# A change to a kernel

A Trainium2 kernel in raw Bass. Each change is traced through the code before it is run; then its result is given, and at the end why.

## The inputs

From the reference program:

~~~python
kernel_name = 'mk_gnn_resnorm_d4_gnn_r32_8f9b25'
~~~

The reference program's inputs, by name, type and shape:

~~~text
x: float32 [50000, 128]
src: int32 [25000]
dst: int32 [25000]
edge_attr_16: float32 [25000, 16]
L0_gnn_W_neigh: float32 [256, 128]
L0_gnn_b_neigh: float32 [128]
L1_gnn_W1: float32 [128, 128]
L1_gnn_W2: float32 [128, 128]
L2_gnn_Wl: float32 [512, 128]
L2_gnn_bl: float32 [512]
L2_gnn_Wr: float32 [512, 128]
L2_gnn_br: float32 [512]
L2_gnn_We: float32 [512, 16]
L2_gnn_att: float32 [4, 128]
L2_gnn_conv_bias: float32 [128]
L2_gnn_g1: float32 [128]
L2_gnn_beta1: float32 [128]
L2_gnn_W1: float32 [256, 128]
L2_gnn_b1: float32 [256]
L2_gnn_W2: float32 [128, 256]
L2_gnn_b2: float32 [128]
L2_gnn_g2: float32 [128]
L2_gnn_beta2: float32 [128]
L3_gnn_W1: float32 [128, 128]
L3_gnn_att_src1: float32 [2, 64]
L3_gnn_att_dst1: float32 [2, 64]
L3_gnn_b1: float32 [128]
L3_gnn_Wsk1: float32 [128, 128]
L3_gnn_bsk1: float32 [128]
L3_gnn_W2: float32 [128, 128]
L3_gnn_att_src2: float32 [2, 64]
L3_gnn_att_dst2: float32 [2, 64]
L3_gnn_b2: float32 [128]
L3_gnn_Wsk2: float32 [128, 128]
L3_gnn_bsk2: float32 [128]
~~~

## The kernel

This version passes the check below. Parts that the changes do not touch are left out, as marked.

~~~python
from contextlib import ExitStack
import numpy as np
import concourse.bass as bass
from concourse import mybir
F32, I32, F16, BF16, U16 = mybir.dt.float32, mybir.dt.int32, mybir.dt.float16, mybir.dt.bfloat16, mybir.dt.uint16
ALU, ACT, AX = mybir.AluOpType, mybir.ActivationFunctionType, mybir.AxisListType
P = 128
D = 128
NODES, EDGES = 50000, 25000
GB = 4
BLOCK = P * GB
SLOT = 6
NB = -(-NODES // BLOCK)
# ... lines 14 to 16 left out
J = TURN * -(-EDGES // (P * TURN))
EPAD = P * J
TURNS = J // TURN
ROW = D + 4
HEADS, HD = 4, 4 * D
# ... lines 22 to 26 left out
BIG = 1.0e30
# ... lines 28 to 36 left out
EQ = EPAD // TILE
EV, FED = 4, 10
# ... lines 39 to 44 left out
    def __init__(self, nc, name, freed=""):
        self.nc, self.name, self.stack, self.sems = nc, name, ExitStack(), []
        self.freed_names, self.freed = freed.split(), []
# ... lines 48 to 54 left out
    def sb(self, name, shape, dt=F32):
        return self.stack.enter_context(self.nc.sbuf_tensor(f"{self.name}_{name}", shape, dt))
    def ps(self, name, shape, dt=F32):
        return self.stack.enter_context(self.nc.psum_tensor(f"{self.name}_{name}", shape, dt))
    def sem(self, name):
        s = self.nc.alloc_semaphore(f"{self.name}_{name}")
        self.sems.append(s)
        return s
# ... lines 63 to 71 left out
def slot_sems(ph, name, slots=SLOT):
    sems = Slots(ph.sem(f"{name}{s}") for s in range(slots))
    if name in ph.freed_names:
        sems.base = 1
        ph.freed.append(sems)
    return sems
def order_sem(ph, name, per_turn=1):
# ... lines 79 to 84 left out
def done(engine, sems, turn, s, per_turn=1):
    if sems.order:
        engine.wait_ge(sems[s], (turn * SLOT + s + 1) * per_turn + sems.base)
        return
    engine.wait_ge(sems[s], (turn + 1) * per_turn + sems.base)
def free(engine, sems, turn, s, per_turn=1):
    if sems.order:
        assert sems.base == SLOT * per_turn
        engine.wait_ge(sems[s], (turn * SLOT + s + 1) * per_turn)
        return
    assert sems.base == 1
    engine.wait_ge(sems[s], turn * per_turn + 1)
def bank_free(engine, sems, turn, s, per_turn=1, banks=1):
    n = (turn * SLOT + s + 1 - banks if sems.order else turn + (s - banks) // SLOT + 1) * per_turn + sems.base
    if not isinstance(n, int) or n > 0:
        engine.wait_ge(sems[(s - banks) % SLOT], n)
# ... lines 101 to 108 left out
    def sb(name, shape, dt=F32):
        return stack.enter_context(nc.sbuf_tensor(name, shape, dt))
    keep.ident, keep.ones = sb("ident", [P, P]), sb("ones", [P, P])
    keep.ident_h, keep.ones_h = sb("ident_h", [P, P], F16), sb("ones_h", [P, P], F16)
    keep.tri_h, keep.iota_h = sb("tri_h", [P, P], F16), sb("iota_h", [P, LOW], F16)
    keep.ones_b, keep.ident_b = sb("ones_b", [P, P], BF16), sb("ident_b", [P, P], BF16)
    keep.eps, keep.minus_half, keep.minus_one = (sb(n, [P, GB]) for n in ("eps", "minus_half", "minus_one"))
    keep.node_of, keep.from_one, keep.chunk_no = sb("node_of", [P, TILE]), sb("from_one", [P, STEPS]), sb("chunk_no", [P, 2])
# ... lines 117 to 150 left out
    with Phase(nc, name, freed="written") as ph:
# ... lines 152 to 181 left out
            def _(sp):
                pass_on(sp, scattered, written)
            @block.scalar
            def _(act):
                ph.free_slots(act)
# ... lines 187 to 284 left out
        def _(sp):
            keys = (dst, src) if attr is not None else (src, dst)
            for i, a in enumerate(keys):
                sp.dma_start(ends[:, i, :], a.rearrange("(p j) -> p j", p=P)).then_inc(ends_in, 16)
            if attr is not None:
                sp.dma_start(pay[:, :, 2:2 + ATT_IN], attr.rearrange("(p j) a -> p j a", p=P)).then_inc(loaded, 16)
        @block.gpsimd
        def _(pool):
            pool.wait_ge(ends_in, 32)
            pool.tensor_copy(pay[:, :, 0], ends[:, 0, :]).then_inc(loaded, 1)
            pool.tensor_copy(pay[:, :, 1], ends[:, 1, :]).then_inc(loaded, 1)
# ... lines 296 to 300 left out
        def _(sp):
            sp.dma_start(pay[:, :, :], rows.rearrange("(p j) w -> p j w", p=P)).then_inc(loaded, 16)
# ... lines 303 to 315 left out
    def sb(n, shape, dt=F32):
        return stack.enter_context(nc.sbuf_tensor(f"{name}_{n}", shape, dt))
# ... lines 318 to 335 left out
        after, before = ph.sb("after", [P, 1]), ph.sb("before", [P, 1])
# ... lines 337 to 344 left out
        with nc.Block() as block, nc.allow_non_contiguous_dma(reason="one word of an edge's payload"):
            @block.sync
            def _(sp):
                sp.dma_start(pay[:, :, :], view).then_inc(loaded, 16)
                sp.wait_ge(preset, 2)
                sp.dma_start(after[0:P - 1, :], view[1:P, 0, 0:1]).then_inc(loaded, 16)
                sp.dma_start(before[1:P, :], view[0:P - 1, J - 1, 0:1]).then_inc(loaded, 16)
            @block.scalar
            def _(act):
                if full:
                    act.wait_ge(loaded, 48)
                    act.activation(e.att[:, :, :], pay[:, :, 2:WD], ACT.Copy)
# ... lines 357 to 403 left out
            def _(pe):
                pe.wait_ge(diag_ready, 2)
                pe.matmul(spread[:, :, :], keep.ones[:, :], diag[:, :, :], start=True, stop=True).then_inc(spread_done, 1)
# ... lines 407 to 447 left out
        self.engine, self.sem, self.first, self.n = engine, sem, first, 0
# ... lines 449 to 452 left out
    def wait(self, place):
        self.engine.wait_ge(self.sem, self.first + place)
# ... lines 455 to 468 left out
        weighed, added, summed = ph.sem("weighed"), ph.sem("added"), ph.sem("summed")
# ... lines 470 to 512 left out
            def _(pe):
                pe.wait_ge(summed, groups)
                pe.matmul(carry_ps[:, 0:D], e.carry[:, :], rows[:, J - 1, 0:D], start=True, stop=True).then_inc(carried, 1)
def edge_sum(nc, keep, name, e, agg, prepare):
    out_width = agg.shape[1]
    with Phase(nc, name, freed="written") as ph:
# ... lines 519 to 527 left out
            def _(act):
                ph.free_slots(act)
            @block.sync
            def _(sp):
                pass_on(sp, scattered, written)
# ... lines 533 to 572 left out
            def _(pe):
                pe.wait_ge(summed, TURNS * SLOTS)
                pe.matmul(carry_ps[:, 0:D], e.carry[:, :], msg[:, SLOTS - 1, GC - 1, 0:D], start=True, stop=True)\
                    .then_inc(carried, 1)
def walk_tables(nc, keep, name, rows, words, stack):
    e = Edges()
    def sb(n, shape, dt=F32):
        return stack.enter_context(nc.sbuf_tensor(f"{name}_{n}", shape, dt))
# ... lines 581 to 586 left out
        first, starts, seen = ph.sb("first", [EQ, 2]), ph.sb("starts", [EQ, 2]), ph.sb("seen", [EQ, 2])
# ... lines 588 to 597 left out
            def _(sp):
                sp.dma_start(pay[:, :, :], rows.rearrange("(q r) w -> q r w", q=EQ)).then_inc(loaded, 16)
            @block.scalar
            def _(act):
                act.wait_ge(turned, 1)
                act.activation(e.other_i[:, :].rearrange("p (q h) -> p h q", h=2), other_ps[:, :, 0:EQ], ACT.Copy)
# ... lines 604 to 669 left out
        stored = [ph.sem(f"stored{k}") for k in range(EV)]
# ... lines 671 to 687 left out
            def _(dve):
                start.prepare(dve, rows)
                with dve.Fori(0, BATCHES // HOTS) as turn:
                    for s in range(HOTS):
                        dve.wait_ge(steps_done, turn * (HOTS * STEPB) + (s + 1) * STEPB)
                        for k in range(STEPB):
                            ins = dve.tensor_scalar(hot[:, s, k, :], keep.node_of[:, :],
                                                    e.krel[:, bass.ds(turn * (HOTS * STEPB) + s * STEPB + k, 1)], None, ALU.is_equal)
                        ins.then_inc(hot_ready, 1)
# ... lines 697 to 776 left out
        self.own = own
# ... lines 778 to 803 left out
    steps = (HEADS - 1) * GC
    def __init__(self, keep, xt, wl, bl_parts, alpha):
        self.keep, self.xt, self.wl, self.bl_parts, self.alpha = keep, xt, wl, bl_parts, alpha
# ... lines 807 to 810 left out
        self.xl_ready, self.used, self.first_head = ph.sem("xl_ready"), ph.sem("used"), ph.sem("first_head")
# ... lines 812 to 833 left out
        def _(pe):
            def product(turn, c):
                s, k = c // GC, c % GC
                if k == 0:
                    pe.wait_ge(copied, turn * SLOTS + s + 1)
                after(pe, self.used, turn, c, GC, TURN)
                pe.matmul(self.xl_ps[k][:, :], xg[:, s % 2, k, :], self.wl[:, :], start=True, stop=False)
                pe.matmul(self.xl_ps[k][:, :], self.keep.ones_b[0:3, :], self.bl_parts[0:3, :],
                          start=False, stop=True).then_inc(self.xl_ready, 1)
            pipeline(pe, (0, product), per_turn=TURN, total=J)
# ... lines 844 to 865 left out
GAT_HEADS, GAT_D = 2, D // 2
# ... lines 867 to 870 left out
class Steps:
    def __init__(self, engine, sem, turn, per_turn):
        self.engine, self.sem, self.first, self.per_turn, self.n = engine, sem, turn * per_turn, per_turn, 0
    def __call__(self, ins):
        ins.then_inc(self.sem, 1)
        self.n += 1
    def wait(self):
        self.engine.wait_ge(self.sem, self.first + self.n)
LN_EPS = 1e-05
BANKS, YBANKS = 2, 3
# ... lines 881 to 883 left out
        used = sp.snap(turn + 1)
# ... lines 885 to 890 left out
def norm_sums(dve, aside, r, stats, mv, done):
    for g in range(GB):
        ins = dve.bn_stats(stats[:, g, :], r[:, g, :])
    aside(ins)
    aside.wait()
    dve.sem_inc(aside.sem, 1)
    aside.n += 1
    for g in range(GB):
        ins = dve.bn_aggr(mv[:, g, :], stats[:, g, :])
    ins.then_inc(done, 1)
NORM_STEPS = 2
# ... lines 902 to 914 left out
def norm_act(act, r, rstd, shift, out):
    for g in range(GB):
        ins = act.activation(out[:, g, 0:D], r[:, g, :], ACT.Identity, bias=shift[:, g:g + 1], scale=rstd[:, g:g + 1])
    return ins
def norm_apply(dve, r, mv, rstd, out):
    for g in range(GB):
        ins = dve.tensor_scalar(out[:, g, 0:D], r[:, g, :], mv[:, g, 0:1], rstd[:, g:g + 1], ALU.subtract, ALU.mult)
# ... lines 922 to 926 left out
    most = max(lag for lag, _ in stages)
    first = most // per_turn + 1
# ... lines 929 to 933 left out
    for turn in range(first):
# ... lines 935 to 937 left out
    for turn in range(total // per_turn, -(-(total + most) // per_turn)):
# ... lines 939 to 943 left out
        xs, ag = ph.sb("xs", [P, SLOT, GB, D]), ph.sb("ag", [P, SLOT, GB, ROW])
        shift, q, part = ph.sb("shift", [P, SLOT, GB]), ph.sb("q", [P, SLOT, 2, GB]), ph.sb("part", [P, SLOT, GB])
# ... lines 946 to 950 left out
        stats, mv, rstd = ph.sb("stats", [P, SLOT, GB, 6]), ph.sb("mv", [P, SLOT, GB, 2]), ph.sb("rstd", [P, SLOT, GB])
# ... lines 952 to 956 left out
        weights, added = ph.sem("weights"), slot_sems(ph, "added")
        x_in, ag_in = slot_sems(ph, "x_in"), slot_sems(ph, "ag_in")
        stored = slot_sems(ph, "stored")
        turned, moved, y_ready, x1_ready, steps = (
            slot_sems(ph, "turned"), slot_sems(ph, "moved"), slot_sems(ph, "y_ready"), slot_sems(ph, "x1_ready"), ph.sem("steps"))
        sums_ready, rstd_ready, cleared, norm_step = (
            slot_sems(ph, "sums_ready"), slot_sems(ph, "rstd_ready"), ph.sem("cleared"), ph.sem("norm_step"))
# ... lines 964 to 1087 left out
def node_gcn(nc, keep, y1, agg, w, beta, x2):
    with Phase(nc, "n1", freed="xp_ready turned y_ready sums_ready stored out_ready") as ph:
        w1, w2, wm, mix_t = ph.sb("w1", [P, D]), ph.sb("w2", [P, D]), ph.sb("wm", [P, D]), ph.sb("mix_t", [P, D])
        near = ph.sb("near", [P, D])
        ys, ag = ph.sb("ys", [P, SLOT, GB, ROW]), ph.sb("ag", [P, SLOT, GB, D])
        xp, xt = ph.sb("xp", [P, SLOT, GB, D]), ph.sb("xt", [P, SLOT, GB, P])
        o = ph.sb("o", [P, SLOT, GB, D])
        stats, mv, rstd = ph.sb("stats", [P, SLOT, GB, 6]), ph.sb("mv", [P, SLOT, GB, 2]), ph.sb("rstd", [P, SLOT, GB])
        shift = ph.sb("shift", [P, SLOT, GB])
# ... lines 1097 to 1099 left out
        y_in, ag_in, stored = slot_sems(ph, "y_in"), slot_sems(ph, "ag_in"), slot_sems(ph, "stored")
        xp_ready, turned, moved, y_ready, out_ready = (
            slot_sems(ph, n) for n in ("xp_ready", "turned", "moved", "y_ready", "out_ready"))
        sums_ready, rstd_ready, pool_step, steps = slot_sems(ph, "sums_ready"), slot_sems(ph, "rstd_ready"), ph.sem("pool_step"), ph.sem("steps")
        with nc.Block() as block:
            @block.sync
            def _(sp):
                for to, of in zip((w1, w2), w):
                    sp.dma_start(to[:, :], of).then_inc(weights, 16)
                def load(turn, s, used):
                    sp.wait_ge(sums_ready[s], used)
                    sp.dma_start(ys[:, s], block_rows(y1, turn, s)).then_inc(y_in[s], 16)
                    sp.wait_ge(xp_ready[s], used)
                    sp.dma_start(ag[:, s], block_rows(agg, turn, s)).then_inc(ag_in[s], 16)
                every_block(sp, load)
            @block.gpsimd
            def _(pool):
                def deviation(turn, s):
                    st = Steps(pool, pool_step, turn * SLOT + s, 2)
                    done(pool, sums_ready, turn, s)
                    st(pool.tensor_tensor(rstd[:, s, :], mv[:, s, :, 1], keep.minus_half[:, :], ALU.pow))
                    st.wait()
                    st(pool.tensor_tensor(shift[:, s, :], mv[:, s, :, 0], rstd[:, s, :], ALU.mult))
                    st.wait()
                    pool.tensor_tensor(shift[:, s, :], shift[:, s, :], keep.minus_one[:, :], ALU.mult).then_inc(rstd_ready[s], 1)
                pipeline(pool, (4, deviation))
            @block.tensor
            def _(pe):
                pe.wait_ge(w_ready, 1)
                pe.transpose(t_ps[0][:, 0, :], w1[:, :], keep.ident[:, :]).then_inc(w_turned, 1)
# ... lines 1130 to 1148 left out
            def _(act):
                ph.free_slots(act)
                def apply(turn, s):
                    done(act, rstd_ready, turn, s)
                    free(act, stored, turn, s, 16)
                    norm_act(act, y_ps[s % YBANKS], rstd[:, s], shift[:, s], o[:, s]).then_inc(out_ready[s], 1)
# ... lines 1155 to 1158 left out
                def store(turn, s):
                    done(act, out_ready, turn, s)
                    act.dma_start(block_rows(x2, turn, s), o[:, s]).then_inc(stored[s], 16)
# ... lines 1162 to 1165 left out
            def _(dve):
# ... lines 1167 to 1185 left out
                def sums(turn, s):
# ... lines 1187 to 1192 left out
                    st.wait()
                    dve.sem_inc(steps, 1)
# ... lines 1195 to 1197 left out
                    st.wait()
                    dve.scalar_tensor_tensor(mv[:, s, :, 1], ys[:, s, :, D], LN_EPS, mv[:, s, :, 1], ALU.mult, ALU.add)\
                        .then_inc(sums_ready[s], 1)
# ... lines 1201 to 1209 left out
def gatv2_weights(nc, keep, stack, w):
    g = Keep()
    def sb(name, shape, dt=F32):
        return stack.enter_context(nc.sbuf_tensor(f"gat2_{name}", shape, dt))
    g.wl, g.wr, g.att = sb("wl", [P, HD]), sb("wr", [P, HD]), sb("att", [P, HD])
    g.edge, g.bl_parts = sb("edge", [PARTS_IN, HD], BF16), sb("bl_parts", [3, HD], BF16)
    with Phase(nc, "g2w") as ph:
# ... lines 1217 to 1222 left out
        with nc.Block() as block:
            @block.sync
            def _(sp):
                sp.dma_start(both[0:1, 0, :], w["bl"].unsqueeze(0)).then_inc(loaded, 16)
                sp.dma_start(both[0:1, 1, :], w["br"].unsqueeze(0)).then_inc(loaded, 16)
                sp.dma_start(we[:, :], w["We"]).then_inc(loaded, 16)
                sp.dma_start(conv[:, :], w["conv_bias"].unsqueeze(0)).then_inc(loaded, 16)
# ... lines 1230 to 1242 left out
            def _(dve):
                link = linked(dve, chain)
                dve.wait_ge(loaded, 64)
                link(dve.tensor_tensor(both[0:1, 2, :], both[0:1, 0, :], both[0:1, 1, :], ALU.add))
                own = both[0:1, 0, :].rearrange("o (h d) -> o h d", h=HEADS)
                link(dve.tensor_tensor(own, own, conv[:, :].unsqueeze(1).broadcast_to([1, HEADS, D]), ALU.add))
                split_bf16(dve, link, both[0:1, 0, :], both[0:1, 1, :], [p[0:1, :] for p in part])
                split_bf16(dve, link, both[0:1, 2, :], both[0:1, 1, :], [p[0:1, :] for p in bias_part])
                split_bf16(dve, link, we[:, :], we_rest[:, :], [p[:, :] for p in we_part])
                dve.sem_inc(summed, 1)
    return g
def gatv2_logits(nc, keep, e, g, x, xt, logits, conv_bias, agg):
    with Phase(nc, "lg", freed="turned") as ph:
# ... lines 1256 to 1262 left out
        sums = ph.sb("sums", [P, 2, HEADS, GC])
# ... lines 1264 to 1266 left out
        gathered = slot_sems(ph, "gathered", SLOTS)
        turned = slot_sems(ph, "turned", SLOTS)
# ... lines 1269 to 1272 left out
        with nc.Block() as block:
            @block.sync
            def _(sp):
                for k in range(GB):
                    sp.dma_start(no_edges[:, k, :], conv_bias.partition_broadcast(P)).then_inc(biased, 16)
                sp.wait_ge(biased, 16 * GB)
                with sp.Fori(0, NB) as b:
                    sp.dma_start(agg.rearrange("(b p g) d -> b p g d", p=P, g=GB)[bass.ds(b, 1)].squeeze(0), no_edges[:, :, :])\
                        .then_inc(begun, 16)
                sp.wait_ge(begun, 16 * NB)
            @block.gpsimd
            def _(pool):
                for g in range(J // GC):
                    free(pool, turned, g // SLOTS, g % SLOTS, GC)
                    for k in range(GC):
                        c = g * GC + k
                        for i, of in enumerate((e.other_i, e.key_i)):
                            pool.indirect_dma_start(out=rows[:, g % SLOTS, k, i, :], out_offset=None, in_=x,
                                                    in_offset=bass.IndirectOffsetOnAxis(ap=of[:, c:c + 1], axis=0))\
                                .then_inc(gathered[g % SLOTS], 16)
            @block.tensor
            def _(pe):
                def turn_over(turn, c):
# ... lines 1296 to 1304 left out
                def product(turn, c):
# ... lines 1306 to 1314 left out
            def _(act):
                ph.free_slots(act)
                def move(turn, c):
# ... lines 1318 to 1322 left out
                def low(turn, c):
                    act.wait_ge(z_ready, turn * TURN + c + 1)
                    after(act, scored, turn, c, 2, TURN)
                    act.activation(z[:, c % 2, :], z_ps[c % 2][:, :], ACT.Copy, scale=SLOPE).then_inc(z_low, 1)
                pipeline(act, (0, move), (1, low), per_turn=TURN, total=J)
            @block.vector
            def _(dve):
                ones = len(ATT_PARTS) * ATT_IN
                dve.memset(parts[:, :, :, ones:PARTS_IN], 1.0).then_inc(parts_ready, 1)
                def split(turn, c):
# ... lines 1333 to 1341 left out
                    st.wait()
                    st(dve.tensor_tensor(rest[:, q], att, parts[:, q, :, 0:ATT_IN], ALU.subtract))
                    st.wait()
                    st(dve.tensor_copy(part(3, 2), rest[:, q].unsqueeze(2).broadcast_to([P, GC, 2, ATT_IN])))
                    st.wait()
                    st(dve.tensor_tensor(rest[:, q], rest[:, q], parts[:, q, :, 3 * ATT_IN:4 * ATT_IN], ALU.subtract))
                    st.wait()
                    dve.tensor_copy(parts[:, q, :, 5 * ATT_IN:6 * ATT_IN], rest[:, q]).then_inc(parts_ready, 1)
                def move(turn, c):
# ... lines 1351 to 1357 left out
                def score(turn, c):
# ... lines 1359 to 1367 left out
                    if k == GC - 1:
                        dve.wait_ge(scored, turn * TURN + c + 1)
                        dve.tensor_copy(logits[:, :, bass.ds(turn * TURN + s * GC, GC)], sums[:, s % 2]).then_inc(grouped, 1)
                pipeline(dve, (0, split), (4, move), (5, leaky), (6, score), per_turn=TURN, total=J)
SLOPE = 0.2
def softmax(nc, keep, e, heads, logits, out, name, make_logits=None, top=None, total=None):
    with Phase(nc, name) as ph:
        mem = reduce_memory(ph, heads)
        red = ph.sb("red", [P, heads, J])
        chain, ready, done = ph.sem("chain"), ph.sem("ready"), ph.sem("done")
        top = top if top is not None else red[:, :, :]
        with nc.Block() as block:
            @block.vector
            def _(dve):
# ... lines 1382 to 1388 left out
                sums = total if total is not None else red[:, :, :]
# ... lines 1390 to 1395 left out
            def _(act):
                act.wait_ge(ready, 1)
                act.activation(out, logits, ACT.Exp).then_inc(done, 1)
            @block.tensor
            def _(pe):
                for n in range(2):
                    spread_ends(pe, keep, heads, mem[1], mem[5], mem[6], mem[7], 2 * heads * (n + 1))
# ... lines 1403 to 1413 left out
        def sb(n, shape):
            return stack.enter_context(nc.sbuf_tensor(f"{name}_{n}", shape, F32))
# ... lines 1416 to 1424 left out
                def _(dve):
                    dve.tensor_scalar(a_row[:, :], e.key_i[:, :], ROW // GAT_HEADS, ROW // GAT_HEADS - 1, ALU.mult, ALU.add)\
                        .then_inc(rows_known, 1)
# ... lines 1428 to 1455 left out
def node_gatv2(nc, keep, x2, agg, w, gat, x3, h3):
    with Phase(nc, "n2", freed="y_ready h_out h_ready turned3 x3_out turned1 x3_ready residual f_ready") as ph:
# ... lines 1458 to 1462 left out
        xs, ag = ph.sb("xs", [P, SLOT, GB, D]), ph.sb("ag", [P, SLOT, GB, D])
# ... lines 1464 to 1466 left out
        shift = [ph.sb(f"shift{i}", [P, SLOT, GB]) for i in range(3)]
        stats = [ph.sb(f"stats{i}", [P, SLOT, GB, 6]) for i in range(3)]
        mv, rstd = [ph.sb(f"mv{i}", [P, SLOT, GB, 2]) for i in range(3)], [ph.sb(f"rstd{i}", [P, SLOT, GB]) for i in range(3)]
# ... lines 1470 to 1475 left out
        x_in, ag_in, x3_out, h_out = (slot_sems(ph, n) for n in ("x_in", "ag_in", "x3_out", "h_out"))
        added, sums1, rstd1, normed1 = (order_sem(ph, n) for n in ("added", "sums1", "rstd1", "normed1"))
        turned1, moved1, f_ready, y_ready = (order_sem(ph, n) for n in ("turned1", "moved1", "f_ready", "y_ready"))
        gelued, h_kept = (order_sem(ph, n, 2) for n in ("gelued", "h_kept"))
        x_added, sums2, rstd2, normed2, scaled2, residual = (
            order_sem(ph, n) for n in ("x_added", "sums2", "rstd2", "normed2", "scaled2", "residual"))
        sums3, rstd3, x3_ready = (order_sem(ph, n) for n in ("sums3", "rstd3", "x3_ready"))
        turned3, moved3, h_ready = (order_sem(ph, n) for n in ("turned3", "moved3", "h_ready"))
        pool_steps, taken, go = [ph.sem(f"pool_steps{i}") for i in range(3)], [ph.sem(f"taken{i}") for i in range(3)], ph.sem("go")
        n_weights = 16 * (len(names) + 8)
        with nc.Block() as block, nc.allow_non_contiguous_dma(reason="the FFN's first bias, a column for each half"):
            @block.sync
            def _(sp):
# ... lines 1489 to 1494 left out
                for i, n in enumerate(("g1", "beta1")):
                    sp.dma_start(column[:, i:i + 1], w[n].unsqueeze(1)).then_inc(weights, 16)
# ... lines 1497 to 1502 left out
                def load(turn, s, used):
                    free(sp, residual, turn, s)
                    sp.dma_start(xs[:, s], block_rows(x2, turn, s)).then_inc(x_in[s], 16)
                    sp.dma_start(ag[:, s], block_rows(agg, turn, s)).then_inc(ag_in[s], 16)
                every_block(sp, load)
            @block.gpsimd
            def _(pool):
# ... lines 1510 to 1513 left out
                def deviation(i, sums, out):
# ... lines 1515 to 1526 left out
            def _(dve):
# ... lines 1528 to 1538 left out
                def first_add(turn, s):
# ... lines 1540 to 1542 left out
                    dve.tensor_tensor(r1[:, s], xs[:, s], ag[:, s], ALU.add).then_inc(added[s], 1)
# ... lines 1544 to 1569 left out
                def second_residual(turn, s):
                    done(dve, scaled2, turn, s)
                    done(dve, x_added, turn, s)
                    dve.tensor_tensor(r2[:, s % 2], r2[:, s % 2], xs[:, s], ALU.add).then_inc(residual[s], 1)
# ... lines 1574 to 1577 left out
            def _(pe):
# ... lines 1579 to 1584 left out
                def ffn2(turn, s):
                    done(pe, gelued, turn, s, 2)
                    bank_free(pe, normed2, turn, s, 1, BANKS)
                    pe.matmul(y_ps[s % BANKS][:, :, :], keep.ones_b[0:3, :], bias_parts[:, :, :], start=True, stop=False,
                              skip_group_check=True)
                    for g in range(GB):
                        pe.matmul(y_ps[s % BANKS][:, g, :], xt1[:, s, g, :], g1_diag[:, :], start=False, stop=False,
                                  skip_group_check=True)
# ... lines 1593 to 1620 left out
                pipeline(pe, (2, ffn1), (6, turn3), (3, ffn2), (7, product3), (1, turn1))
            @block.scalar
            def _(act):
# ... lines 1624 to 1630 left out
                def first_norm(turn, s):
                    done(act, rstd1, turn, s)
                    norm_act(act, r1[:, s], rstd[0][:, s], shift[0][:, s], r1[:, s]).then_inc(normed1[s], 1)
                def third_norm(turn, s):
                    done(act, rstd3, turn, s)
                    free(act, x3_out, turn, s, 16)
                    free(act, turned3, turn, s)
                    norm_act(act, r2[:, s % 2], rstd[2][:, s], shift[2][:, s], x3s[:, s]).then_inc(x3_ready[s], 1)
                def move3(turn, s):
                    done(act, turned3, turn, s)
                    bank_free(act, h_ready, turn, s, 1, 2)
                    act.activation(xt3[:, s % 2], t3_ps[:, :, :], ACT.Copy).then_inc(moved3[s], 1)
                def keep_h(turn, s):
                    done(act, h_ready, turn, s)
                    free(act, h_out, turn, s, 16)
                    for j in range(2):
                        act.activation(ho[:, s, 2 * j:2 * j + 2, :], h_ps[j][:, :, :], ACT.Copy).then_inc(h_kept[s], 1)
                def move1(turn, s):
                    done(act, turned1, turn, s)
                    free(act, y_ready, turn, s)
                    act.activation(xt1[:, s], t1_ps[:, :, :], ACT.Copy).then_inc(moved1[s], 1)
                def gelu(turn, s):
                    done(act, f_ready, turn, s)
                    bank_free(act, y_ready, turn, s, 1, 2)
                    for j in range(2):
                        act.activation(gt[:, s % 2, j], f_ps[j][:, :, :], ACT.Gelu, bias=b1g[:, j:j + 1]).then_inc(gelued[s], 1)
                pipeline(act, (8, store_h), (2, gelu), (5, third_norm), (5, store_x3), (1, first_norm), (6, move3), (7, keep_h),
                         (1, move1))
                for s in range(SLOT):
                    done(act, x3_out, last_turn(s), s, 16)
                    done(act, h_out, last_turn(s), s, 16)
class Attend:
    FIRST_STEPS, LAST_STEPS = 6, 3
    def __init__(self, ph, hs, ag):
# ... lines 1665 to 1672 stand in the diff
        self.less_ready, self.exps_ready, self.share_ready = (slot_sems(ph, n) for n in ("less_ready", "exps_ready", "share_ready"))
        self.u_ready = slot_sems(ph, "u_ready")
    def load(self, sp, turn, s, used, h, agg):
        sp.wait_ge(self.u_ready[s], used)
# ... lines 1677 to 1721 stand in the diff
        waug, tmp, b1, b2 = ph.sb("waug", [P, ROW]), ph.sb("tmp", [P, D]), ph.sb("b1", [P, 2]), ph.sb("b2", [P, 2, D])
        bias1, bias2 = ph.sb("bias1", [P, 1]), ph.sb("bias2", [P, D])
        xs, xb, xt, ht = (ph.sb(n, [P, SLOT, GB, D]) for n in ("xs", "xb", "xt", "ht"))
        hs, ag, ho = (ph.sb(n, [P, SLOT, GB, ROW]) for n in ("hs", "ag", "ho"))
        a = Attend(ph, hs, ag)
        t_ps, r_ps, s_ps = (ph.ps(n, [P, GB, P]) for n in ("t_ps", "r_ps", "s_ps"))
        h_ps = [ph.ps(f"h_ps{j}", [P, 2, ROW]) for j in range(2)]
        weights, chain, w_ready = ph.sem("weights"), ph.sem("chain"), ph.sem("w_ready")
        x_in, added, turned, moved, r_ready, relued = (slot_sems(ph, n) for n in ("x_in", "added", "turned", "moved", "r_ready", "relued"))
        weighed = slot_sems(ph, "weighed")
        product_ready, s_ready, h_kept, s_out, h_out = (slot_sems(ph, n) for n in ("product_ready", "s_ready", "h_kept", "s_out", "h_out"))
        n_weights = 16 * 9
        with nc.Block() as block, nc.allow_non_contiguous_dma(reason="two biases, a float on each partition"):
            @block.sync
            def _(sp):
                for to, of in ((wsk1, one["Wsk"]), (wsk2, two["Wsk"]), (wh, two["W"])):
                    sp.dma_start(to[:, :], of).then_inc(weights, 16)
                for i, n in enumerate(("att_src", "att_dst")):
                    sp.dma_start(att[:, i, :], two[n].rearrange("h c -> (h c)").partition_broadcast(P)).then_inc(weights, 16)
                for i, n in enumerate(("b", "bsk")):
                    sp.dma_start(b1[:, i:i + 1], one[n].unsqueeze(1)).then_inc(weights, 16)
                    sp.dma_start(b2[:, i, :], two[n].partition_broadcast(P)).then_inc(weights, 16)
                def load(turn, s, used):
                    sp.wait_ge(turned[s], used)
                    sp.wait_ge(added[s], used)
                    sp.dma_start(xs[:, s], block_rows(x3, turn, s)).then_inc(x_in[s], 16)
                    a.load(sp, turn, s, used, h3, agg)
                every_block(sp, load)
            @block.gpsimd
            def _(pool):
                pool.wait_ge(w_ready, 1)
                def add(turn, s):
                    done(pool, x_in, turn, s, 16)
                    free(pool, s_out, turn, s, 16)
                    pool.tensor_tensor(xb[:, s], xs[:, s], wide(bias2[:, :]), ALU.add).then_inc(added[s], 1)
# ... lines 1757 to 1763 stand in the diff
                dve.wait_ge(weights, n_weights)
                attention_weights(dve, link, waug[:, :], wh[:, :], att[:, 0, :], att[:, 1, :], tmp[:, :])
                link(dve.tensor_tensor(bias1[:, :], b1[:, 0:1], b1[:, 1:2], ALU.add))
                link(dve.tensor_tensor(bias2[:, :], b2[:, 0, :], b2[:, 1, :], ALU.add))
                dve.sem_inc(w_ready, 1)
                def total(turn, s):
                    done(dve, product_ready, turn, s)
# ... lines 1771 to 1781 stand in the diff
                def turn_over(turn, s):
                    done(pe, x_in, turn, s, 16)
                    bank_free(pe, moved, turn, s)
                    for g in range(GB):
                        ins = pe.transpose(t_ps[:, g, :], xs[:, s, g, :], keep.ident[:, :])
                    ins.then_inc(turned[s], 1)
                def residual(turn, s):
                    done(pe, moved, turn, s)
                    done(pe, a.u_ready, turn, s)
                    bank_free(pe, relued, turn, s)
                    pe.matmul(r_ps[:, :, :], wsk1[:, :], xt[:, s], start=True, stop=False, skip_group_check=True)
                    for g in range(GB):
                        ins = pe.matmul(r_ps[:, g, :], a.u[:, s, 0, g, :], keep.ident[:, :], start=False, stop=g == GB - 1,
                                        skip_group_check=True)
                    ins.then_inc(r_ready[s], 1)
                def product(turn, s):
                    done(pe, relued, turn, s)
                    bank_free(pe, s_ready, turn, s)
                    bank_free(pe, h_kept, turn, s, 2)
                    for g in range(GB):
                        pe.matmul(s_ps[:, g, :], ht[:, s, g, :], wsk2[:, :], start=True, stop=True)
# ... lines 1803 to 1809 stand in the diff
                act.wait_ge(w_ready, 1)
                def store(turn, s):
                    done(act, s_ready, turn, s)
                    act.dma_start(block_rows(s2, turn, s), xb[:, s]).then_inc(s_out[s], 16)
                    done(act, h_kept, turn, s, 2)
                    act.dma_start(block_rows(h2, turn, s), ho[:, s]).then_inc(h_out[s], 16)
                def keep_h(turn, s):
                    done(act, product_ready, turn, s)
                    free(act, h_out, turn, s, 16)
                    for j in range(2):
                        act.activation(ho[:, s, 2 * j:2 * j + 2, :], h_ps[j][:, :, :], ACT.Copy).then_inc(h_kept[s], 1)
                def move(turn, s):
                    done(act, turned, turn, s)
                    free(act, r_ready, turn, s)
                    act.activation(xt[:, s], t_ps[:, :, :], ACT.Copy).then_inc(moved[s], 1)
                def relu(turn, s):
# ... lines 1826 to 1850 stand in the diff
            def _(pool):
                def deviation(turn, s):
                    done(pool, sums_ready, turn, s)
# ... lines 1854 to 1881 stand in the diff
                def store(turn, s):
                    done(act, out_ready, turn, s)
                    act.dma_start(block_rows(out, turn, s), os[:, s]).then_inc(stored[s], 16)
# ... lines 1885 to 1892 stand in the diff
    with Phase(nc, "fd") as ph:
        key, after_i = ph.sb("key", [P, J], I32), ph.sb("after_i", [P, 1], I32)
        flags, count = ph.sb("flags", [P, J]), ph.sb("count", [P, 1])
        total_ps = ph.ps("total_ps", [P, 1])
        loaded, chain, counted, summed, preset = (ph.sem(n) for n in ("loaded", "chain", "counted", "summed", "preset"))
        view = dst.rearrange("(p j) -> p j", p=P)
        with nc.Block() as block, nc.allow_non_contiguous_dma(reason="the first edge of each partition"):
            @block.sync
            def _(sp):
                sp.dma_start(key[:, :], view).then_inc(loaded, 16)
                sp.wait_ge(preset, 1)
                sp.dma_start(after_i[0:P - 1, :], view[1:P, 0:1]).then_inc(loaded, 16)
            @block.vector
            def _(dve):
                link = linked(dve, chain)
                dve.memset(after_i[:, :], NPAD).then_inc(preset, 1)
                dve.wait_ge(loaded, 32)
                dve.tensor_tensor(flags[:, 0:J - 1], key[:, 0:J - 1], key[:, 1:J], ALU.is_gt)
                link(dve.tensor_tensor(flags[:, J - 1:J], key[:, J - 1:J], after_i[:, :], ALU.is_gt))
                dve.tensor_reduce(count[:, :], flags[:, :], AX.X, ALU.add).then_inc(counted, 1)
                dve.wait_ge(summed, 1)
                link(dve.tensor_copy(descents[:, :], total_ps[:, :]))
            @block.tensor
            def _(pe):
                pe.wait_ge(counted, 1)
                pe.matmul(total_ps[:, :], keep.ones[:, :], count[:, :], start=True, stop=True).then_inc(summed, 1)
def lay_out_sorted(nc, src, dst, attr, target):
    with Phase(nc, "lo") as ph:
        pay = ph.sb("pay", [P, J, WD])
        loaded, stored = ph.sem("loaded"), ph.sem("stored")
        with nc.Block() as block:
            n_loads = load_edges(nc, src, dst, attr)(block, ph, pay, loaded)
            @block.scalar
            def _(act):
                act.wait_ge(loaded, n_loads)
                act.dma_start(target.rearrange("(p j) w -> p j w", p=P), pay[:, :, :]).then_inc(stored, 16)
                act.wait_ge(stored, 16)
def gnn(nc, x, src, dst, attr, sage, gcn, gat2, gat, out):
# ... lines 1931 to 1933 left out
    agg_dst, m1 = dram("agg_dst", (NPAD, ROW)), dram("m1", (NPAD, ROW))
    y1, h3, h4 = (dram(n, (NPAD, ROW)) for n in ("y1", "h3", "h4"))
    z2, x2, x3, s4, agg2 = (dram(n, (NPAD, D)) for n in ("z2", "x2", "x3", "s4", "agg2"))
    with ExitStack() as stack:
        keep = Keep()
# ... lines 1939 to 1993 left out
~~~

## The check

Each version is built for the chip and then run in the instruction-level simulator with its race detector on. The run must end, and the outputs must be finite and agree with the reference within bounds. A version can fail by a data race, a semaphore race, a deadlock, NaN or inf, wrong values, a read of memory that it has not written, or a refusal by the build. The simulator fills memory that was never written with NaN and refuses most reads of bytes that still belong to an earlier tile.

## Change 1, to the kernel above

~~~diff
--- before.py
+++ after.py
@@ -1665,8 +1665,8 @@
         self.hs, self.ag = hs, ag
         self.own, self.top = ph.sb("own", [P, SLOT, GB, GAT_HEADS]), ph.sb("top", [P, SLOT, GB, GAT_HEADS])
         self.most = ph.sb("most", [P, SLOT, GB, GAT_HEADS])
-        self.less, self.exps = ph.sb("less", [P, SLOT, 2, GB, GAT_HEADS]), ph.sb("exps", [P, SLOT, 2, GB, GAT_HEADS])
-        self.total, self.share = ph.sb("total", [P, SLOT, GB, GAT_HEADS]), ph.sb("share", [P, SLOT, 2, GB, GAT_HEADS])
+        self.less, self.exps = ph.sb("less", [P, 2, SLOT, GB, GAT_HEADS]), ph.sb("exps", [P, 2, SLOT, GB, GAT_HEADS])
+        self.total, self.share = ph.sb("total", [P, SLOT, GB, GAT_HEADS]), ph.sb("share", [P, 2, SLOT, GB, GAT_HEADS])
         self.u = ph.sb("u", [P, SLOT, 2, GB, D])
         self.steps = [ph.sem(f"attend_steps{i}") for i in range(3)]
         self.h_in, self.ag_in = slot_sems(ph, "h_in"), slot_sems(ph, "ag_in")
@@ -1677,45 +1677,54 @@
         sp.dma_start(self.hs[:, s], block_rows(h, turn, s)).then_inc(self.h_in[s], 16)
         sp.dma_start(self.ag[:, s], block_rows(agg, turn, s)).then_inc(self.ag_in[s], 16)
     def first(self, dve, turn, s):
-        a, h = self, GAT_HEADS
-        st = Steps(dve, a.steps[0], turn * SLOT + s, a.FIRST_STEPS)
-        done(dve, a.h_in, turn, s, 16)
-        done(dve, a.ag_in, turn, s, 16)
+        if s % 2 == 0:
+            return
+        a, h, two = self, GAT_HEADS, slice(s - 1, s + 1)
+        st = Steps(dve, a.steps[0], turn * (SLOT // 2) + s // 2, a.FIRST_STEPS)
+        for k in (s - 1, s):
+            done(dve, a.h_in, turn, k, 16)
+            done(dve, a.ag_in, turn, k, 16)
         free(dve, a.exps_ready, turn, s)
-        st(dve.tensor_tensor(a.own[:, s], a.hs[:, s, :, D:D + h], a.hs[:, s, :, D + h:ROW], ALU.add))
-        st(dve.tensor_scalar(a.top[:, s], a.ag[:, s, :, D + h:ROW], 0.0, -BIG, ALU.is_equal, ALU.mult))
+        st(dve.tensor_tensor(a.own[:, two], a.hs[:, two, :, D:D + h], a.hs[:, two, :, D + h:ROW], ALU.add))
+        st(dve.tensor_scalar(a.top[:, two], a.ag[:, two, :, D + h:ROW], 0.0, -BIG, ALU.is_equal, ALU.mult))
         st.wait()
-        st(dve.scalar_tensor_tensor(a.own[:, s], a.own[:, s], SLOPE, a.own[:, s], ALU.mult, ALU.max))
-        st(dve.tensor_tensor(a.top[:, s], a.top[:, s], a.ag[:, s, :, D:D + h], ALU.add))
+        st(dve.scalar_tensor_tensor(a.own[:, two], a.own[:, two], SLOPE, a.own[:, two], ALU.mult, ALU.max))
+        st(dve.tensor_tensor(a.top[:, two], a.top[:, two], a.ag[:, two, :, D:D + h], ALU.add))
         st.wait()
-        st(dve.tensor_tensor(a.most[:, s], a.top[:, s], a.own[:, s], ALU.max))
+        st(dve.tensor_tensor(a.most[:, two], a.top[:, two], a.own[:, two], ALU.max))
         st.wait()
-        st(dve.tensor_tensor(a.less[:, s, 0], a.top[:, s], a.most[:, s], ALU.subtract))
-        dve.tensor_tensor(a.less[:, s, 1], a.own[:, s], a.most[:, s], ALU.subtract).then_inc(a.less_ready[s], 1)
+        st(dve.tensor_tensor(a.less[:, 0, two], a.top[:, two], a.most[:, two], ALU.subtract))
+        dve.tensor_tensor(a.less[:, 1, two], a.own[:, two], a.most[:, two], ALU.subtract).then_inc(a.less_ready[s], 1)
     def exp(self, act, turn, s):
+        if s % 2 == 0:
+            return
         done(act, self.less_ready, turn, s)
         free(act, self.share_ready, turn, s)
-        act.activation(self.exps[:, s], self.less[:, s], ACT.Exp).then_inc(self.exps_ready[s], 1)
+        act.activation(self.exps[:, :, s - 1:s + 1], self.less[:, :, s - 1:s + 1], ACT.Exp).then_inc(self.exps_ready[s], 1)
     def last(self, dve, turn, s):
-        a = self
-        st = Steps(dve, a.steps[1], turn * SLOT + s, a.LAST_STEPS)
+        if s % 2 == 0:
+            return
+        a, two = self, slice(s - 1, s + 1)
+        st = Steps(dve, a.steps[1], turn * (SLOT // 2) + s // 2, a.LAST_STEPS)
         done(dve, a.exps_ready, turn, s)
-        st(dve.tensor_tensor(a.total[:, s], a.ag[:, s, :, D + GAT_HEADS:ROW], a.exps[:, s, 0], ALU.mult))
+        st(dve.tensor_tensor(a.total[:, two], a.ag[:, two, :, D + GAT_HEADS:ROW], a.exps[:, 0, two], ALU.mult))
         st.wait()
-        st(dve.scalar_tensor_tensor(a.total[:, s], a.total[:, s], 1e-16, a.exps[:, s, 1], ALU.add, ALU.add))
+        st(dve.scalar_tensor_tensor(a.total[:, two], a.total[:, two], 1e-16, a.exps[:, 1, two], ALU.add, ALU.add))
         st.wait()
-        free(dve, a.u_ready, turn, s)
-        st(dve.reciprocal(a.total[:, s], a.total[:, s]))
+        for k in (s - 1, s):
+            free(dve, a.u_ready, turn, k)
+        st(dve.reciprocal(a.total[:, two], a.total[:, two]))
         st.wait()
-        dve.tensor_tensor(a.share[:, s], a.exps[:, s], a.total[:, s].unsqueeze(1).broadcast_to([P, 2, GB, GAT_HEADS]),
-                          ALU.mult).then_inc(a.share_ready[s], 1)
+        for i in range(2):
+            ins = dve.tensor_tensor(a.share[:, i, two], a.exps[:, i, two], a.total[:, two], ALU.mult)
+        ins.then_inc(a.share_ready[s], 1)
     def weigh(self, engine, turn, s, which):
         a = self
-        done(engine, a.share_ready, turn, s)
+        done(engine, a.share_ready, turn, s | 1)
         rows = (a.ag, a.hs)[which]
         return engine.tensor_tensor(a.u[:, s, which].rearrange("p g (h c) -> p g h c", h=GAT_HEADS),
                                     rows[:, s, :, 0:D].rearrange("p g (h c) -> p g h c", h=GAT_HEADS),
-                                    a.share[:, s, which].unsqueeze(3).broadcast_to([P, GB, GAT_HEADS, GAT_D]), ALU.mult)
+                                    a.share[:, which, s].unsqueeze(3).broadcast_to([P, GB, GAT_HEADS, GAT_D]), ALU.mult)
 def node_gat(nc, keep, x3, h3, agg, one, two, s2, h2):
     with Phase(nc, "n3", freed="h_out product_ready r_ready share_ready exps_ready u_ready s_out turned added") as ph:
         wsk1, wsk2, wh, att = ph.sb("wsk1", [P, D]), ph.sb("wsk2", [P, D]), ph.sb("wh", [P, D]), ph.sb("att", [P, 2, D])
@@ -1757,7 +1766,7 @@
                 def combine(turn, s):
                     done(pool, weighed, turn, s, 2)
                     pool.tensor_tensor(a.u[:, s, 0], a.u[:, s, 0], a.u[:, s, 1], ALU.add).then_inc(a.u_ready[s], 1)
-                pipeline(pool, (1, combine), (0, add))
+                pipeline(pool, (2, combine), (0, add))
             @block.vector
             def _(dve):
                 link = linked(dve, chain)
@@ -1771,11 +1780,10 @@
                     done(dve, added, turn, s)
                     dve.tensor_tensor(xb[:, s], xb[:, s], s_ps[:, :, :], ALU.add).then_inc(s_ready[s], 1)
                 def weigh(turn, s):
-                    a.last(dve, turn, s)
                     free(dve, r_ready, turn, s)
                     for i in range(2):
                         a.weigh(dve, turn, s, i).then_inc(weighed[s], 1)
-                pipeline(dve, (0, lambda turn, s: a.first(dve, turn, s)), (1, weigh), (3, total))
+                pipeline(dve, (0, lambda turn, s: a.first(dve, turn, s)), (1, lambda turn, s: a.last(dve, turn, s)), (2, weigh), (4, total))
             @block.tensor
             def _(pe):
                 pe.wait_ge(w_ready, 1)
@@ -1803,7 +1811,7 @@
                     for g in range(GB):
                         ins = pe.matmul(h_ps[g // 2][:, g % 2, :], ht[:, s, g, :], waug[:, :], start=True, stop=True)
                     ins.then_inc(product_ready[s], 1)
-                pipeline(pe, (3, product), (2, residual), (0, turn_over))
+                pipeline(pe, (4, product), (3, residual), (0, turn_over))
             @block.scalar
             def _(act):
                 ph.free_slots(act)
@@ -1826,25 +1834,27 @@
                     done(act, r_ready, turn, s)
                     free(act, product_ready, turn, s)
                     act.activation(ht[:, s], r_ps[:, :, :], ACT.Relu, bias=bias1[:, 0:1]).then_inc(relued[s], 1)
-                pipeline(act, (4, store), (0, lambda turn, s: a.exp(act, turn, s)), (3, keep_h), (2, relu), (0, move))
+                pipeline(act, (5, store), (0, lambda turn, s: a.exp(act, turn, s)), (4, keep_h), (3, relu), (0, move))
                 for s in range(SLOT):
                     done(act, s_out, last_turn(s), s, 16)
                     done(act, h_out, last_turn(s), s, 16)
 def node_last(nc, keep, s2, h2, agg, out):
-    with Phase(nc, "n4", freed="weighed stored share_ready exps_ready u_ready out_ready sums_ready") as ph:
-        ss, os, r = (ph.sb(n, [P, SLOT, GB, D]) for n in ("ss", "os", "r"))
+    with Phase(nc, "n4", freed="added share_ready exps_ready u_ready out_ready stored weighed") as ph:
+        ss, os = (ph.sb(n, [P, SLOT, GB, D]) for n in ("ss", "os"))
         hs, ag = (ph.sb(n, [P, SLOT, GB, ROW]) for n in ("hs", "ag"))
         a = Attend(ph, hs, ag)
+        r_ps = [ph.ps(f"r_ps{q}", [P, GB, D]) for q in range(YBANKS)]
         stats, mv, rstd = ph.sb("stats", [P, SLOT, GB, 6]), ph.sb("mv", [P, SLOT, GB, 2]), ph.sb("rstd", [P, SLOT, GB])
-        s_in, sums_ready, rstd_ready, out_ready, stored = (slot_sems(ph, n) for n in ("s_in", "sums_ready", "rstd_ready", "out_ready", "stored"))
-        shift, own_steps, weighed = ph.sb("shift", [P, SLOT, GB]), ph.sem("own_steps"), slot_sems(ph, "weighed")
-        dve_steps, pool_steps = ph.sem("dve_steps"), ph.sem("pool_steps")
+        s_in, added, sums_ready, rstd_ready, out_ready, stored = (
+            slot_sems(ph, n) for n in ("s_in", "added", "sums_ready", "rstd_ready", "out_ready", "stored"))
+        shift, weighed, dve_steps, pool_steps = ph.sb("shift", [P, SLOT, GB]), slot_sems(ph, "weighed"), ph.sem("dve_steps"), ph.sem("pool_steps")
         with nc.Block() as block:
             @block.sync
             def _(sp):
                 def load(turn, s, used):
                     sp.wait_ge(weighed[s], used)
                     a.load(sp, turn, s, used, h2, agg)
+                    sp.wait_ge(added[s], used)
                     sp.dma_start(ss[:, s], block_rows(s2, turn, s)).then_inc(s_in[s], 16)
                 every_block(sp, load)
             @block.gpsimd
@@ -1854,28 +1864,33 @@
                     norm_shift(pool, keep, Steps(pool, pool_steps, turn * SLOT + s, SHIFT_STEPS), mv[:, s], rstd[:, s, :],
                                shift[:, s, :], rstd_ready[s])
                 def own(turn, s):
-                    free(pool, sums_ready, turn, s)
-                    st = Steps(pool, own_steps, turn * SLOT + s, 1)
-                    st(a.weigh(pool, turn, s, 1))
-                    st.wait()
-                    done(pool, s_in, turn, s, 16)
-                    pool.tensor_tensor(a.u[:, s, 1], ss[:, s], a.u[:, s, 1], ALU.add).then_inc(a.u_ready[s], 1)
-                pipeline(pool, (3, deviation), (1, own))
+                    free(pool, added, turn, s)
+                    a.weigh(pool, turn, s, 1).then_inc(a.u_ready[s], 1)
+                pipeline(pool, (4, deviation), (2, own))
+            @block.tensor
+            def _(pe):
+                def add(turn, s):
+                    bank_free(pe, out_ready, turn, s, 1, YBANKS)
+                    done(pe, s_in, turn, s, 16)
+                    pe.matmul(r_ps[s % YBANKS][:, :, :], keep.ident[:, :], ss[:, s], start=True, stop=False, skip_group_check=True)
+                    done(pe, weighed, turn, s)
+                    pe.matmul(r_ps[s % YBANKS][:, :, :], keep.ident[:, :], a.u[:, s, 0], start=False, stop=False, skip_group_check=True)
+                    done(pe, a.u_ready, turn, s)
+                    pe.matmul(r_ps[s % YBANKS][:, :, :], keep.ident[:, :], a.u[:, s, 1], start=False, stop=True,
+                              skip_group_check=True).then_inc(added[s], 1)
+                pipeline(pe, (2, add))
             @block.vector
             def _(dve):
                 def sums(turn, s):
-                    done(dve, a.u_ready, turn, s)
-                    done(dve, weighed, turn, s)
-                    st = Steps(dve, dve_steps, turn * SLOT + s, NORM_STEPS + 1)
+                    done(dve, added, turn, s)
+                    st = Steps(dve, dve_steps, turn * SLOT + s, NORM_STEPS)
                     free(dve, out_ready, turn, s)
-                    st(dve.tensor_tensor(r[:, s], a.u[:, s, 1], a.u[:, s, 0], ALU.add))
-                    st.wait()
-                    norm_sums(dve, st, r[:, s], stats[:, s], mv[:, s], sums_ready[s])
+                    norm_sums(dve, st, r_ps[s % YBANKS], stats[:, s], mv[:, s], sums_ready[s])
                 def weigh(turn, s):
-                    a.last(dve, turn, s)
-                    free(dve, sums_ready, turn, s)
+                    free(dve, added, turn, s)
                     a.weigh(dve, turn, s, 0).then_inc(weighed[s], 1)
-                pipeline(dve, (0, lambda turn, s: a.first(dve, turn, s)), (1, weigh), (2, sums))
+                pipeline(dve, (2, weigh), (0, lambda turn, s: a.first(dve, turn, s)), (3, sums),
+                         (1, lambda turn, s: a.last(dve, turn, s)))
             @block.scalar
             def _(act):
                 ph.free_slots(act)
@@ -1885,8 +1900,8 @@
                 def apply(turn, s):
                     done(act, rstd_ready, turn, s)
                     free(act, stored, turn, s, 16)
-                    norm_act(act, r[:, s], rstd[:, s], shift[:, s], os[:, s]).then_inc(out_ready[s], 1)
-                pipeline(act, (4, store), (3, apply), (0, lambda turn, s: a.exp(act, turn, s)))
+                    norm_act(act, r_ps[s % YBANKS], rstd[:, s], shift[:, s], os[:, s]).then_inc(out_ready[s], 1)
+                pipeline(act, (5, store), (0, lambda turn, s: a.exp(act, turn, s)), (4, apply))
                 for s in range(SLOT):
                     done(act, stored, last_turn(s), s, 16)
 def find_descents(nc, keep, dst, descents):
~~~

### Trace

1. Inventory, in diff order.
- `Attend.__init__`: `less`, `exps` and `share` become `[P, 2, SLOT, GB, GAT_HEADS]`; sizes are unchanged.
- `first`, `exp`, `last`: return on even `s`, and handle slots `s-1` and `s` on odd `s`. Only the odd entries of `less_ready`, `exps_ready` and `share_ready` are incremented by work.
- `Attend.weigh`: waits `share_ready[s | 1]` and reads `share[:, which, s]`.
- `node_gat`: `last` becomes its own stage at lag 1, `weigh` and `combine` move to 2, `total` and `product` to 4, `residual` and `relu` to 3, `keep_h` to 4, `store` to 5.
- `node_last`: SBUF `r` becomes three PSUM tiles `r_ps`, with a new tensor block, a new semaphore `added` and new lags. The vector list is `(2, weigh), (0, first), (3, sums), (1, last)`. `sums_ready` leaves the freed list and `added` enters it.

2. Do the step counts hold? `first` calls `st` for own, top, own, top, most and less half 0: 6 = `FIRST_STEPS`. `last` calls it for total, total and reciprocal: 3 = `LAST_STEPS`. The base index `turn * (SLOT // 2) + s // 2` gives 0, 1, 2 for s = 1, 3, 5 and 3 for s = 1 of turn 1. Pairs are counted without a gap. In `sums`, the addition's step is gone and `NORM_STEPS = 2` matches `aside(ins)` plus `aside.n += 1`.

3. Are the merged operands legal? `a.hs[:, two, :, D:D + h]` is `[P, 2, 4, 2]`, a partition and three free dims. `a.exps[:, :, s - 1:s + 1]` is `[P, 2, 2, 4, 2]`, written with four free dims. Its last three are contiguous: slot step 8, block step 2, element step 1, so it reduces to `[P, 2, 16]`. Whether the builder folds it is not printed; the pattern itself needs only two free dims. A small doubt remains here.

4. Can `share` be overwritten early? `last` waits `free(dve, a.u_ready, turn, k)` for k = s-1 and s. For turn 1, s = 1 it needs `u_ready[0]` and `u_ready[1]` ≥ 2, meaning turn 0's use is finished. In `node_last` the gpsimd `weigh` increments `u_ready` directly, and the vector engine's own reads of `share` come earlier on its queue than the reciprocal, whose completion `st.wait()` waits for before the share product. Likewise `exps` is protected by `free(act, self.share_ready, turn, s)`, and `less` by the `free` on `exps_ready`.

5. Are `ag` and `hs` reloaded under `last`, which now reads two slots? `load` waits `u_ready[s]`, and in `node_last` also `weighed[s]`. For even slot 0, both come after `share_ready[1]`, incremented by the last share product. That follows every logit-column read of slot 0, so the reload is ordered.

6. Run `node_gat` on the vector engine, with block = step minus lag.
- Step 1: `first(1)` handles blocks 0 and 1; `last(0)` returns.
- Step 2: `first(2)` returns, `last(1)` increments `share_ready[1]`, then `weigh(0)` waits `share_ready[1]`. The producer is listed ahead of the consumer.
- Step 3: `last(2)` returns; `weigh(1)` waits the same value.
- Step 4: `last(3)` precedes `weigh(2)`.

On gpsimd, `combine(0)` is at step 2; on PE, `residual(0)` is at step 3 and `product(0)` at 4; `total(0)` is at 4. The scalar engine's `relu(0)` at step 3 waits `residual(0)`, which depends only on vector work of step 2. At a middle trip, step 8, `last` has block 7 (s = 1, turn 1) and `weigh` block 6 (s = 0). The order is again right. At the end 98 blocks pair evenly, 50000/512 rounding up to 98: the last pair is 96 and 97, s = 0 and 1. This phase closes.

7. Now `node_last`, same arithmetic, with the printed list `(2, weigh), (0, first), (3, sums), (1, last)`.
- Step 0: `first(0)` returns, since s = 0 is even.
- Step 1: `first(1)` issues the pair and increments `less_ready[1]`; `last(0)` returns.
- Step 2: `weigh(0)` comes first. It runs `free(dve, added, turn, s)`, met at 1 by the scalar engine's `ph.free_slots(act)`. Then `a.weigh` runs `done(engine, a.share_ready, turn, s | 1)`, a wait on `share_ready[1]`.

What value? `share_ready` is in the freed list, so `sems.base = 1`, and `done` waits for `(0 + 1) * 1 + 1 = 2`. The free increment gives 1.

8. Who supplies the second increment? Only `ins.then_inc(a.share_ready[s], 1)` in `last` with s = 1. `last(1)` at lag 1 is issued in step 2 too, but it is the final entry of the list, behind `weigh(0)` on the same vector queue. The Trainium skill's PSUM page states that this queue is strict FIFO, so nothing behind a blocked wait can pass it. `last(0)` in step 1 did not do the work, as it returns on even `s`. So the vector engine waits for its own later instruction.

9. Could `pipeline` issue in another order than the list? Its body is among the omitted lines. A descending sort by lag would put `weigh` before `last` in both phases. An ascending sort would rescue this one. The printed callers pass lists in neither order, such as `(8, store_h), (2, gelu), (5, third_norm), (5, store_x3), (1, first_norm)`, which reads as an issue order per step. Only `most = max(lag ...)` is printed of its use of the list, so the listed order is the supported reading rather than a certainty.

10. What do the other engines do? On gpsimd, `own(0)` at step 2 waits `share_ready[1]` ≥ 2 too. PE's `add(0)` waits `weighed[0]`, which never comes. On the scalar engine, `exp(1)` finishes, then `exp(3)` waits `less_ready[3]`, from `first(3)`, which lies behind the stuck wait. No engine other than vector increments `share_ready` beyond the freed value, so nothing breaks the cycle.

11. Remaining places in `node_last`. `r_ps` is `[P, 4, 128]` in fp32, 2 KiB, one bank each, three banks. The first of three matmuls has `start=True` and the last `stop=True`, with 512 output columns. PE reuses a bank after `bank_free(pe, out_ready, turn, s, 1, YBANKS)`: block 3 needs `out_ready[0]` ≥ 2, after `apply(0)`, which itself follows the statistics through `rstd_ready`. Bank access is ordered. `keep.ident` is F32 like `ss` and `u`. Removing `r` frees 12 KiB per partition.

12. Weighing. The layout, step counts, slot reuse and PSUM banks hold. The fault is in `node_last`'s vector list: the pair's share is computed in the same step as the even block's `weigh`, but listed after it. It is met at the third step, on every schedule, given listed issue order. The earlier phase with the same pairing is ordered properly and should run. The expected failure is a hang at `share_ready[1]`, with the doubts being the unseen `pipeline` order and the four-free-dim activation.

Verdict before the run: it deadlocks (chance of passing: 7 in 100).

### Result

The version deadlocked.

~~~text
DeadlockException: Deadlock detected!
simulate(): machine quiescent with 17 timeline(s) still parked — deadlock:
  Core 0: DVE waits for an instruction of its own.
  The program has branches, so an instruction said to be still to come may never run.
  Core 0: DVE is stuck at I-28833 (TensorTensor, kernel.py:1725): n4_share_ready1 (Sem128) is 1 and must be >= 2. DVE I-28844 (TensorTensor, kernel.py:1719) would add 1, but comes 6 instructions after this wait, on the same engine; 2 more instructions would add to it.
  Core 0: SP is stuck at I-28359 (EventSemaphore, just before kernel.py:1677): n4_weighed0 (Sem175) is 1 and must be >= 2. DVE I-28833 (TensorTensor, kernel.py:1725) would add 1, but DVE is stuck at it; 2 more instructions would add to it.
  Core 0: PL is stuck at I-28472 (TensorTensor, kernel.py:1725): n4_share_ready1 (Sem128) i
~~~

## Trying a fix

Steps 7 and 8 of the trace found this fault. I-28833 is `weigh(0)` waiting for `n4_share_ready1` ≥ 2 at value 1; I-28844, 6 instructions later on DVE, is the addition in `last(1)`. SP's stop at `n4_weighed0` follows from it; the PL line is cut. `last` must be issued first.

~~~diff
--- before.py
+++ after.py
@@ -1890,6 +1890,6 @@
                     free(dve, added, turn, s)
                     a.weigh(dve, turn, s, 0).then_inc(weighed[s], 1)
-                pipeline(dve, (2, weigh), (0, lambda turn, s: a.first(dve, turn, s)), (3, sums),
-                         (1, lambda turn, s: a.last(dve, turn, s)))
+                pipeline(dve, (1, lambda turn, s: a.last(dve, turn, s)), (2, weigh),
+                         (0, lambda turn, s: a.first(dve, turn, s)), (3, sums))
             @block.scalar
             def _(act):
~~~

At step 2 `last(1)` now precedes `weigh(0)`. It needs `exp(1)`, which depends on `first(1)` from step 1, so no wait points forward. `sums` at lag 3 follows `weigh` at lag 2, and `apply` at lag 4 returns banks for blocks three later. The lags, counts and memory stay unchanged. The remaining risk is a race or numerical fault in `node_last` that the early hang hid, or an unexpected effect of the left-out `pipeline` body. Chance of passing: 88 in 100.

The patched version passed the check.

The patched version passed, though it was not run on a chip. The patch cures the fault by issuing `last` before `weigh`; it adds no wait and keeps the whole change. The try calls I-28844 "the addition in `last(1)`"; it is the share product, `ALU.mult`, whose completion adds 1 to the semaphore. The forecast's doubt about the left-out `pipeline` body did not come true. `node_gat` already lists `last` ahead of `weigh`, and no other printed list needs mending.

## Why change 1 failed

The rule that decides it is in the Trainium skill's PSUM page: the VectorE queue is strict FIFO, so a wait at its head holds back every later instruction of that engine. Before change 1, `a.last(dve, turn, s)` was the first line of `weigh`, ahead of the wait, and made each block's own share. By the in-order queue a chip would hang too (not run).

The trace in hindsight. Steps 7 and 8 decided it. Two side remarks are false. Step 6: "which depends only on vector work of step 2"; `residual` also runs `done(pe, moved, turn, s)`, incremented by the scalar engine, and waits for `a.u_ready`, incremented by gpsimd's `combine`. The verdict does not use it. Step 9: "The printed callers pass lists in neither order" is too broad, since several printed lists are sorted, such as the descending `(4, product), (3, residual), (0, turn_over)` and the ascending `(0, move), (1, low)`; the list it quotes is in neither order, and that one is enough for its reading.

Step 9 rested on the left-out body of `pipeline`; the message settles that `weigh` is issued before `last`, and the pass of the patched version, where only the listed order differs, bears this out. Step 3's doubt about the activation with four free dims is settled for the builder and the simulator: the patched version keeps that operand and passed. Recounted and right: 6 and 3 steps, 98 blocks, `out_ready[0]` ≥ 2 for block 3, 12 KiB for `r`. The hang hid no second fault that the check finds.

To carry over. When a pipelined stage is merged to handle two slots on the odd one, recompute the step in which the even slot's consumer meets its producer. If both fall in one step on one in-order engine, the producer must be listed first.
